# A change to a kernel

A Trainium2 kernel in Tile. Each change is traced through the code before it is run; then its result is given, and at the end why.

## The inputs

From the reference program:

~~~python
kernel_name = 'mk_sandwich_d1_jaxref_r2_a8ec8b'
~~~

The reference program's inputs, by name, type and shape:

~~~text
L0_attn_x: float32 [8, 2048, 512]
L0_attn_Wq: float32 [512, 512]
L0_attn_bq: float32 [512]
L0_attn_Wk: float32 [512, 512]
L0_attn_bk: float32 [512]
L0_attn_Wv: float32 [512, 512]
L0_attn_bv: float32 [512]
L0_attn_Wo: float32 [512, 512]
L0_attn_bo: float32 [512]
L0_ffn_attn_mask: bool [2048, 2048]
L0_ffn_Wg: float32 [512, 16]
L0_ffn_Wq: float32 [16, 512, 64]
L0_ffn_bq: float32 [16, 64]
L0_ffn_Wkv: float32 [16, 512, 128]
L0_ffn_bkv: float32 [16, 128]
L0_ffn_Wo: float32 [16, 64, 512]
L0_ffn_bo: float32 [512]
L0_ffn_ln_g: float32 [512]
L0_ffn_ln_b: float32 [512]
~~~

## The kernel

This version passes the check below.

~~~python
from contextlib import ExitStack
import concourse.bass as bass
import concourse.tile as tile
from concourse import mybir
from concourse._compat import with_exitstack
from concourse.masks import make_identity
F32 = mybir.dt.float32
BF16 = mybir.dt.bfloat16
AF = mybir.ActivationFunctionType
ALU = mybir.AluOpType
AX = mybir.AxisListType
ET = mybir.EngineType
PSUM = bass.MemoryType.PSUM
DRAM = bass.MemoryType.DRAM
EPS = 1e-5
FAR = -(2.0**100)
@with_exitstack
def head_attention_norms(
    ctx: ExitStack,
    tc: tile.TileContext,
    x: bass.AP,
    wqT: bass.AP,
    bq: bass.AP,
    wkT: bass.AP,
    bk: bass.AP,
    wvT: bass.AP,
    bv: bass.AP,
    woT: bass.AP,
    bo: bass.AP,
    ln_g: bass.AP,
    ln_b: bass.AP,
    out: bass.AP,
):
    nc = tc.nc
    NB, S, E = x.shape
    P = 128
    H, D = 16, 32
    assert NB // H == 0, "experts that take tokens"
    EC = E // P
    Q4 = 4
    UT = 512
    UPB = S // UT
    NU = NB * UPB
    NT = Q4 * NU
    SCALE = 1.0 / D**0.5
    const = ctx.enter_context(tc.tile_pool(name="const", bufs=1))
    xpool = ctx.enter_context(tc.tile_pool(name="xpool", bufs=5))
    pool2 = ctx.enter_context(tc.tile_pool(name="pool2", bufs=2))
    epool = ctx.enter_context(tc.tile_pool(name="epool", bufs=2))
    dpool = ctx.enter_context(tc.tile_pool(name="dpool", bufs=4))
    small = ctx.enter_context(tc.tile_pool(name="small", bufs=8))
    dram = ctx.enter_context(tc.tile_pool(name="dram", bufs=2, space=DRAM))
    ps_sc = ctx.enter_context(tc.tile_pool(name="ps_sc", bufs=2, space=PSUM))
    ps_pj = ctx.enter_context(tc.tile_pool(name="ps_pj", bufs=5, space=PSUM))
    ps_av = ctx.enter_context(tc.tile_pool(name="ps_av", bufs=1, space=PSUM))
    ident = const.tile([P, P], F32, name="ident")
    nhalf = const.tile([P, 1], F32, name="nhalf")
    sel = const.tile([P, P // 2, 2], BF16, name="sel")
    far = const.tile([P, 2 * P, 2], BF16, name="far")
    kx = const.tile([P, Q4, H, P], F32, name="kx")
    ex = const.tile([P, H, Q4, 32], F32, name="ex")
    bo3 = const.tile([P, E], BF16, name="bo3")
    ones = const.tile([P, P], BF16, name="ones")
    def make_masks():
        eye = ident[0:2, 0:2].unsqueeze(1)
        nc.vector.memset(sel, 0.0)
        nc.vector.memset(far, 0.0)
        nc.vector.tensor_copy(sel[0:2], eye.to_broadcast([2, P // 2, 2]))
        nc.vector.tensor_scalar(far[0:2], eye.to_broadcast([2, 2 * P, 2]), -1.0, -FAR, ALU.add, ALU.mult)
    weights, row_const, head_bias = {}, {}, {}
    def load_weight(name, src, parts=1):
        w = const.tile([P, EC, E], F32, name="w" + name)
        n = E // parts
        for i in range(parts):
            f = slice(n * i, n * i + n)
            nc.sync.dma_start(w[:, :, f], src.rearrange("(ec p) f -> p ec f", p=P)[:, :, f])
        weights[name] = w
    def load_head_bias(name, b):
        t = const.tile([P, Q4], F32, name="b" + name)
        with nc.allow_non_contiguous_dma(reason="head biases, once"):
            nc.gpsimd.dma_start(t, b.rearrange("(a p) -> p a", p=P))
        head_bias[name] = t
    def load_row(name, b):
        t = const.tile([P, E], F32, name="r" + name)
        nc.sync.dma_start(t, b.unsqueeze(0).to_broadcast([P, E]))
        row_const[name] = t
    def moments(t, name):
        st = small.tile([P, 6], F32, tag="st", name=f"st_{name}")
        mv = small.tile([P, 2], F32, tag="mv", name=f"mv_{name}")
        nc.vector.bn_stats(st, t)
        nc.vector.bn_aggr(mv, st)
        return mv
    def rsqrt(v, name, mul, add):
        rs = small.tile([P, 1], F32, tag="rs", name=f"rs_{name}")
        nc.gpsimd.tensor_scalar(rs, v, mul, add, ALU.mult, ALU.add)
        nc.gpsimd.tensor_tensor(rs, rs, nhalf, ALU.pow)
        return rs
    def centre_output():
        for i in range(Q4 + 1):
            t = weights["o"][:, i, :] if i < Q4 else row_const["o"]
            mv = moments(t, f"wo{i}")
            nc.vector.tensor_scalar(t, t, mv[:, 0:1], None, ALU.subtract)
        left = epool.tile([P, E], F32, tag="vn", name="left")
        part = epool.tile([P, E], BF16, tag="e", name="part")
        nc.vector.memset(ones, 0.0)
        nc.vector.memset(ones[0:3], 1.0)
        nc.vector.memset(bo3, 0.0)
        nc.vector.tensor_copy(left[0:1], row_const["o"][0:1])
        for i in range(3):
            nc.vector.tensor_copy(part[0:1], left[0:1])
            nc.sync.dma_start(bo3[i : i + 1, :], part[0:1])
            if i < 2:
                nc.vector.tensor_tensor(left[0:1], left[0:1], part[0:1], ALU.subtract)
    xs, xrs, xT = {}, {}, {}
    def load_x(t):
        if t < NT:
            xs[t] = xpool.tile([P, E], F32, tag="x", name=f"x_{t}")
            n, s = divmod(P * t, S)
            nc.sync.dma_start(xs[t], x[n, s : s + P, :])
    def stat_x(t):
        if t < NT:
            mv = moments(xs[t], f"x{t}")
            xrs[t] = mv, rsqrt(mv[:, 1:2], f"x{t}", 1.0, EPS)
    def norm_x(t):
        if t < NT:
            mv, rs = xrs.pop(t)
            nc.vector.tensor_scalar(xs[t], xs[t], mv[:, 0:1], rs, ALU.subtract, ALU.mult)
    def turn_x(t):
        if t < NT:
            u, J = divmod(t, Q4)
            if J == 0:
                xT[u] = pool2.tile([P, EC, UT], F32, tag="xT", name=f"xT_{u}")
            ps = ps_pj.tile([P, EC, P], F32, tag="pj", name=f"px_{t}")
            for ec in range(EC):
                nc.tensor.transpose(ps[:, ec, :], xs[t][:, ec * P : (ec + 1) * P], ident)
            del xs[t]
            return lambda: nc.scalar.copy(xT[u][:, :, P * J : P * J + P], ps)
    qd, vd, scratch = {}, {}, {}
    def project_qk(u, name, a):
        ps = ps_pj.tile([P, UT], F32, tag="pj", name=f"p{name}_{u}_{a}")
        for ec in range(EC):
            nc.tensor.matmul(
                ps, lhsT=weights[name][:, ec, P * a : P * a + P], rhs=xT[u][:, ec, :],
                start=(ec == 0), stop=(ec == EC - 1),
            )
        def evict():
            t = epool.tile([P, Q4, P], F32, tag="qk", name=f"{name}e_{u}_{a}", bufs=5)
            src, dst = ps.rearrange("p (J t) -> p J t", J=Q4), t
            if name == "k":
                src = ps.rearrange("p (J b m) -> p J b m", J=Q4, b=2)
                dst = t.rearrange("p J (m b) -> p J b m", b=2)
            nc.scalar.activation(dst, src, AF.Identity, bias=head_bias[name][:, a : a + 1])
            def write():
                if a == 0:
                    scratch[name] = dram.tile([E, UT], F32, tag=name + "s", name=f"{name}s_{u}")
                nc.sync.dma_start(scratch[name][P * a : P * a + P, :], t.rearrange("p J t -> p (J t)"))
            return write
        return evict
    def spread_qk(u, name):
        src = scratch[name].rearrange("(h d) (J t) -> J d h t", d=D, J=Q4)
        if name == "q":
            qd[u] = pool2.tile([P, H, P], F32, tag="qd", name=f"qd_{u}")
        for J in range(Q4):
            d = slice(32 * J, 32 * J + 32)
            nc.sync.dma_start(qd[u][d] if name == "q" else kx[d, J], src[J])
    def project_v(u, J):
        ps = ps_pj.tile([P, E], F32, tag="pj", name=f"pv_{u}_{J}")
        for ec in range(EC):
            nc.tensor.matmul(
                ps, lhsT=xT[u][:, ec, P * J : P * J + P], rhs=weights["v"][:, ec, :],
                start=(ec == 0), stop=(ec == EC - 1),
            )
        def evict():
            t = epool.tile([P, E], F32, tag="vn", name=f"vn_{u}_{J}")
            nc.vector.tensor_tensor(t, ps, row_const["v"], ALU.add)
            def write():
                if J == 0:
                    scratch["v"] = dram.tile([H, P, Q4, D], F32, tag="vs", name=f"vs_{u}")
                dst = scratch["v"][:, :, J, :].rearrange("h t d -> t h d")
                nc.sync.dma_start(dst, t.rearrange("p (h d) -> p h d", h=H))
            return write
        return evict
    def spread_v(u):
        src = scratch["v"].rearrange("h (b i m) J d -> i (h b) (m J d)", b=2, i=Q4)
        vd[u] = pool2.tile([P, 16, Q4, D], F32, tag="vd", name=f"vd_{u}", bufs=1)
        for i in range(Q4):
            nc.sync.dma_start(vd[u][32 * i : 32 * i + 32].rearrange("p m J d -> p (m J d)"), src[i])
    def project(u, item):
        name, i = item
        return project_v(u, i) if name == "v" else project_qk(u, name, i)
    oT, sm = {}, {}
    def scores(u, c):
        ps = ps_sc.tile([P, 4, P], F32, tag="sc", name=f"sc_{u}_{c}")
        nc.tensor.matmul(
            ps.rearrange("p g k -> p (g k)"),
            lhsT=sel.rearrange("a h p -> a (h p)"),
            rhs=far.rearrange("a h p -> a (h p)"),
            start=True, stop=False,
        )
        for rh in range(4):
            for i in range(Q4):
                m = 16 * i + 4 * c + rh
                nc.tensor.matmul(
                    ps[32 * i : 32 * i + 32, rh, :],
                    lhsT=qd[u].rearrange("p h (b m) -> p (h b) m", b=2)[:, :, m],
                    rhs=kx[:, :, :, 2 * m : 2 * m + 2],
                    start=False, stop=(rh == 3),
                    tile_position=(0, 32 * i),
                )
        sm[c] = ps.rearrange("p r (J k) -> p (r J) k", J=Q4)
    def soft_exp(u, c):
        g = sm[c]
        top = small.tile([P, 16], F32, tag="top", name=f"top_{u}_{c}")
        nc.vector.tensor_reduce(top, g, axis=AX.X, op=ALU.max)
        e = epool.tile([P, 16, 32], F32, tag="e", name=f"e_{u}_{c}")
        nc.vector.tensor_tensor(e, g, top.unsqueeze(2).to_broadcast([P, 16, 32]), ALU.subtract)
        nc.scalar.activation(e, e, AF.Exp, scale=SCALE)
        sm[c] = e
    def soft_scale(u, c):
        e = sm[c]
        den = small.tile([P, 16], F32, tag="den", name=f"den_{u}_{c}")
        nc.vector.tensor_reduce(den, e, axis=AX.X, op=ALU.add)
        nc.vector.reciprocal(den, den)
        nc.gpsimd.tensor_tensor(e, e, den.unsqueeze(2).to_broadcast([P, 16, 32]), ALU.mult)
    def soft_turn(u, c):
        e = sm.pop(c)
        t = epool.tile([P, 16, 32], F32, tag="eT", name=f"eT_{u}_{c}")
        nc.vector.transpose(t.rearrange("p g k -> p (g k)"), e.rearrange("p g k -> p (g k)"))
        for i in range(Q4):
            q = slice(32 * i, 32 * i + 32)
            nc.scalar.copy(ex[q, :, i, :], t[q])
    def weigh(u, c):
        ps = ps_av.tile([P, H, 32], F32, tag="av", name=f"av_{u}_{c}")
        for J in range(Q4):
            for rh in range(4):
                o = ps[32 * rh : 32 * rh + 32].rearrange("p h (J b i) -> p J i h b", J=Q4, b=2)
                nc.tensor.matmul(
                    o[:, J],
                    lhsT=vd[u][:, 4 * c + rh, J, :],
                    rhs=ex[:, 4 * rh + J].rearrange("p i k -> p (i k)"),
                    start=True, stop=True,
                    tile_position=(0, 32 * rh),
                )
        if c == 0:
            oT[u] = pool2.tile([P, Q4, Q4, 32, Q4], F32, tag="oT", name=f"oT_{u}")
        nc.scalar.copy(
            oT[u][:, c].rearrange("p k R h -> p k h R"), ps.rearrange("p (k h) R -> p k h R", k=Q4)
        )
    res, rows = {}, {}
    def rows_of(t, u, k):
        n, w = divmod(u, UPB)
        return t[n].rearrange("(h R) e -> R h e", h=H)[32 * w : 32 * w + 32, 4 * k : 4 * k + 4, :]
    def load_r(u, k):
        res[u, k] = dpool.tile([P, E], F32, tag="r", name=f"r_{u}_{k}")
        nc.sync.dma_start(res[u, k], rows_of(x, u, k))
    def bank(u, k):
        return ps_pj.tile([P, E], F32, tag="pj", name=f"pd_{u}_{k}")
    def project_rows(u, k, ps, cs, bias=False):
        for c in cs:
            nc.tensor.matmul(
                ps,
                lhsT=oT[u][:, c, k].rearrange("p R h -> p (R h)"),
                rhs=weights["o"][:, c, :],
                start=(c == 0), stop=(c == Q4 - 1 and not bias),
            )
        if bias:
            nc.tensor.matmul(ps, lhsT=ones, rhs=bo3, start=False, stop=True)
    def rows_sum(u, k, ps, bias):
        a = dpool.tile([P, E], F32, tag="a", name=f"a_{u}_{k}")
        ss = small.tile([P, 1], F32, tag="ss", name=f"ss_{u}_{k}")
        if bias:
            nc.scalar.activation(a, ps, AF.Square, accum_out=ss)
            y = ps
        else:
            nc.vector.tensor_tensor(a, ps, row_const["o"], ALU.add)
            nc.scalar.activation(ps, a, AF.Square, accum_out=ss)
            y = a
        rows[u, k] = a, y, rsqrt(ss, f"d0_{u}_{k}", 1.0 / E, EPS)
    def rows_add(u, k):
        a, y, rs = rows[u, k]
        r = res[u, k]
        nc.vector.scalar_tensor_tensor(r, y, rs, r, ALU.mult, ALU.add)
        mv = moments(r, f"d1_{u}_{k}")
        rows[u, k] = a, mv, rsqrt(mv[:, 1:2], f"d1_{u}_{k}", 1.0 + EPS, EPS * EPS)
    def rows_gain(u, k):
        a, mv, _ = rows[u, k]
        nc.vector.scalar_tensor_tensor(a, res[u, k], mv[:, 0:1], row_const["g"], ALU.subtract, ALU.mult)
    def rows_shift(u, k):
        a, _, rs = rows[u, k]
        nc.vector.scalar_tensor_tensor(a, a, rs, row_const["b"], ALU.mult, ALU.add)
    def rows_stat(u, k):
        a = rows[u, k][0]
        mv = moments(a, f"d2_{u}_{k}")
        rows[u, k] = a, mv, rsqrt(mv[:, 1:2], f"d2_{u}_{k}", 1.0, EPS)
    def rows_end(u, k):
        a, mv, rs = rows.pop((u, k))
        r = res.pop((u, k))
        nm = small.tile([P, 1], F32, tag="nm", name=f"nm_{u}_{k}")
        nc.vector.scalar_tensor_tensor(nm, mv[:, 0:1], -1.0, rs, ALU.mult, ALU.mult)
        nc.scalar.activation(a, a, AF.Identity, bias=nm, scale=rs)
        nc.gpsimd.tensor_tensor(a, a, r, ALU.add)
        return lambda: nc.sync.dma_start(rows_of(out, u, k), a)
    def order(*names):
        return [(name, i) for name in names for i in range(4)]
    B = order("q", "k", "v")
    def do(f, *args):
        if f is not None:
            return f(*args)
    def first_unit():
        make_identity(nc, ident)
        nc.vector.memset(nhalf, -0.5)
        for t in range(4):
            load_x(t)
        load_head_bias("k", bk)
        load_head_bias("q", bq)
        load_weight("k", wkT, parts=4)
        for t in range(4):
            stat_x(t)
            norm_x(t)
            do(turn_x(t))
        load_weight("q", wqT)
        load_x(4)
        load_weight("v", wvT)
        load_row("v", bv)
        make_masks()
        for J in range(Q4):
            nc.vector.memset(kx[:, J], 0.0)
        nc.gpsimd.memset(ex, 0.0)
        load_x(5)
        load_x(6)
        write = None
        for b, item in enumerate(order("k", "q", "v")):
            evict = project(0, item)
            do(write)
            write = evict()
            if b == 1:
                load_weight("o", woT)
            if b == 2:
                for name, src in (("o", bo), ("g", ln_g), ("b", ln_b)):
                    load_row(name, src)
            if b == 4:
                spread_qk(0, "k")
            if b == 8:
                spread_qk(0, "q")
            if b in (5, 7, 9, 11):
                t = 4 + (b - 5) // 2
                stat_x(t)
                norm_x(t)
                do(turn_x(t))
                load_x(t + 3)
        write()
        centre_output()
        load_x(11)
        stat_x(8)
        norm_x(8)
    def step(u, c):
        s = Q4 * u + c
        d = (u - 1, c - 1) if c else (u - 2, 3)
        if d[0] < 0:
            d = None
        scores(u, c)
        if u >= 1:
            load_r(u - 1, c)
        load_x(s + 12)
        if c == 0:
            spread_v(u)
        if d:
            rows_sum(*d, *pending.pop(), False)
        soft_exp(u, c)
        ea = project(u + 1, B[3 * c])
        if d:
            rows_add(*d)
        soft_scale(u, c)
        if d:
            rows_gain(*d)
        wa = ea()
        soft_turn(u, c)
        eb = project(u + 1, B[3 * c + 1])
        wa()
        if c == 3:
            spread_qk(u + 1, "k")
        if d:
            rows_shift(*d)
            rows_stat(*d)
        wb = eb()
        ex_ = turn_x(s + 8)
        do(ex_)
        stat_x(s + 9)
        ec = project(u + 1, B[3 * c + 2])
        wb()
        store = rows_end(*d) if d else None
        norm_x(s + 9)
        wc = ec()
        weigh(u, c)
        wc()
        if c == 1:
            spread_qk(u + 1, "q")
        do(store)
        if u >= 1:
            ps = bank(u - 1, c)
            project_rows(u - 1, c, ps, range(Q4))
            pending.append((ps,))
    def last_unit(u):
        spread_v(u)
        for k in range(Q4):
            load_r(u - 1, k)
        scores(u, 0)
        ds = [(u - 2, 3)] + [(u - 1, k) for k in range(Q4)]
        banks = {}
        def gather(c, ks):
            for k in ks:
                if c == 0:
                    banks[k] = bank(u, k)
                project_rows(u, k, banks[k], (c,), bias=(c == Q4 - 1))
        rows_sum(*ds[0], *pending.pop(), False)
        store = None
        for c in range(Q4):
            d, nxt = ds[c], ds[c + 1]
            soft_exp(u, c)
            if c < Q4 - 1:
                scores(u, c + 1)
            if c:
                store = rows_end(*ds[c - 1])
            rows_add(*d)
            ps = bank(*nxt)
            project_rows(*nxt, ps, range(Q4), bias=True)
            rows_sum(*nxt, ps, True)
            soft_scale(u, c)
            if c:
                store()
                load_r(u, c - 1)
            rows_gain(*d)
            rows_shift(*d)
            if c:
                weigh(u, c - 1)
                gather(c - 1, (0, 1, 2))
            soft_turn(u, c)
            rows_stat(*d)
        rows_add(*ds[4])
        store = rows_end(*ds[3])
        gather(0, (3,))
        gather(1, (3,))
        gather(2, (3,))
        weigh(u, 3)
        store()
        load_r(u, 3)
        rows_gain(*ds[4])
        rows_shift(*ds[4])
        rows_stat(*ds[4])
        gather(3, range(Q4))
        for k in range(Q4):
            if k == 3:
                store = rows_end(*ds[4])
            rows_sum(u, k, banks[k], True)
        for k in range(Q4 + 2):
            if k < Q4:
                rows_add(u, k)
            do(store)
            store = rows_end(u, k - 2) if k >= 2 else None
            if k < Q4:
                rows_gain(u, k)
            if 1 <= k <= Q4:
                rows_shift(u, k - 1)
                rows_stat(u, k - 1)
        store()
    pending = []
    with tc.manual_schedule():
        first_unit()
        for s in range(NT - Q4):
            step(*divmod(s, Q4))
        last_unit(NU - 1)
_SHAPE = (8, 2048, 512)
def kernel(**inputs):
    import numpy as _np
    import concourse.bacc as _bacc
    import concourse.tile as _tile
    from concourse import mybir as _mybir
    from concourse.bass_utils import run_bass_kernel_spmd as _run
    nc = _bacc.Bacc("TRN2", target_bir_lowering=False, num_devices=1)
    arrays, args = {}, []
    def give(name, a):
        a = _np.ascontiguousarray(a)
        arrays[f"in_{name}_dram"] = a
        args.append(nc.dram_tensor(f"in_{name}_dram", a.shape, _mybir.dt.from_np(a.dtype), kind="ExternalInput").ap())
    give("x", inputs["L0_attn_x"])
    for m in "qkvo":
        give(f"w{m}T", _np.asarray(inputs[f"L0_attn_W{m}"]).T)
        give(f"b{m}", inputs[f"L0_attn_b{m}"])
    give("ln_g", inputs["L0_ffn_ln_g"])
    give("ln_b", inputs["L0_ffn_ln_b"])
    args.append(nc.dram_tensor("out_dram", _SHAPE, _mybir.dt.float32, kind="ExternalOutput").ap())
    with _tile.TileContext(nc) as tc:
        head_attention_norms(tc, *args)
    r = _run(nc, [arrays], core_ids=[0])
    return r.results[0]["out_dram"]
~~~

## The check

Each version is built for the chip and then run in the instruction-level simulator with its race detector on. The run must end, and the outputs must be finite and agree with the reference within bounds. A version can fail by a data race, a semaphore race, a deadlock, NaN or inf, wrong values, a read of memory that it has not written, or a refusal by the build. The simulator fills memory that was never written with NaN and refuses most reads of bytes that still belong to an earlier tile. Tile gives a tile its slot at its first write; tiles of one tag take their slots in the order in which the code first writes them, while other ready work may be reordered; a deadlock over slots is found when the kernel is built. The race detector takes semaphore waits and drains, with what follows from them, as order. Queue order serves between TensorE's matmuls and transposes, except in the row-tile case below; on another engine it does not order a compute instruction's write after an earlier compute instruction's read, whatever the distance. It also counts as data races, when nothing orders them, two engines on one PSUM bank and 32-partition quadrant, reads included; two matmuls from different row tiles of one tiling mode into one bank and quadrant; and two Pool instructions in which different Q7 cores both read or both write the same 16 partitions, the cores being counted from each operand's start partition. A wait on an engine's compute instruction covers its earlier compute instructions. Most reads of SBUF or PSUM bytes last written under another tensor's name are refused, padding included.

## Change 1, to the kernel above

~~~diff
--- before.py
+++ after.py
@@ -47,7 +47,7 @@
     xpool = ctx.enter_context(tc.tile_pool(name="xpool", bufs=5))
     pool2 = ctx.enter_context(tc.tile_pool(name="pool2", bufs=2))
     epool = ctx.enter_context(tc.tile_pool(name="epool", bufs=2))
-    dpool = ctx.enter_context(tc.tile_pool(name="dpool", bufs=4))
+    dpool = ctx.enter_context(tc.tile_pool(name="dpool", bufs=3))
     small = ctx.enter_context(tc.tile_pool(name="small", bufs=8))
     dram = ctx.enter_context(tc.tile_pool(name="dram", bufs=2, space=DRAM))
     ps_sc = ctx.enter_context(tc.tile_pool(name="ps_sc", bufs=2, space=PSUM))
@@ -57,7 +57,7 @@
     nhalf = const.tile([P, 1], F32, name="nhalf")
     sel = const.tile([P, P // 2, 2], BF16, name="sel")
     far = const.tile([P, 2 * P, 2], BF16, name="far")
-    kx = const.tile([P, Q4, H, P], F32, name="kx")
+    kx = [const.tile([P, Q4, H, 32], F32, name=f"kx{i}") for i in range(2)]
     ex = const.tile([P, H, Q4, 32], F32, name="ex")
     bo3 = const.tile([P, E], BF16, name="bo3")
     ones = const.tile([P, P], BF16, name="ones")
@@ -147,8 +147,8 @@
             t = epool.tile([P, Q4, P], F32, tag="qk", name=f"{name}e_{u}_{a}", bufs=5)
             src, dst = ps.rearrange("p (J t) -> p J t", J=Q4), t
             if name == "k":
-                src = ps.rearrange("p (J b m) -> p J b m", J=Q4, b=2)
-                dst = t.rearrange("p J (m b) -> p J b m", b=2)
+                src = ps.rearrange("p (g b m) -> p g b m", b=2, m=16)
+                dst = t.rearrange("p J (g m b) -> p (J g) b m", m=16, b=2)
             nc.scalar.activation(dst, src, AF.Identity, bias=head_bias[name][:, a : a + 1])
             def write():
                 if a == 0:
@@ -156,13 +156,13 @@
                 nc.sync.dma_start(scratch[name][P * a : P * a + P, :], t.rearrange("p J t -> p (J t)"))
             return write
         return evict
-    def spread_qk(u, name):
-        src = scratch[name].rearrange("(h d) (J t) -> J d h t", d=D, J=Q4)
+    def spread(u, name, c):
         if name == "q":
-            qd[u] = pool2.tile([P, H, P], F32, tag="qd", name=f"qd_{u}")
+            qd[u, c] = pool2.tile([P, H, 32], F32, tag="qd", name=f"qd_{u}_{c}", bufs=3)
+        src = scratch[name].rearrange("(h d) (J c t) -> c J d h t", d=D, J=Q4, c=Q4)[c]
         for J in range(Q4):
-            d = slice(32 * J, 32 * J + 32)
-            nc.sync.dma_start(qd[u][d] if name == "q" else kx[d, J], src[J])
+            p = slice(32 * J, 32 * J + 32)
+            nc.sync.dma_start(qd[u, c][p] if name == "q" else kx[c % 2][p, J], src[J])
     def project_v(u, J):
         ps = ps_pj.tile([P, E], F32, tag="pj", name=f"pv_{u}_{J}")
         for ec in range(EC):
@@ -180,17 +180,20 @@
                 nc.sync.dma_start(dst, t.rearrange("p (h d) -> p h d", h=H))
             return write
         return evict
-    def spread_v(u):
-        src = scratch["v"].rearrange("h (b i m) J d -> i (h b) (m J d)", b=2, i=Q4)
-        vd[u] = pool2.tile([P, 16, Q4, D], F32, tag="vd", name=f"vd_{u}", bufs=1)
+    def spread_v(u, half):
+        src = scratch["v"].rearrange("h (c b i r) J d -> i b h c (r J d)", c=Q4, b=2, i=Q4)
+        vd[u, half] = pool2.tile([P, 2, 4, Q4, D], F32, tag="vd", name=f"vd_{u}_{half}")
         for i in range(Q4):
-            nc.sync.dma_start(vd[u][32 * i : 32 * i + 32].rearrange("p m J d -> p (m J d)"), src[i])
+            for b in range(2):
+                dst = vd[u, half][32 * i + b : 32 * i + 32 : 2].rearrange("p c r J d -> p c (r J d)")
+                nc.sync.dma_start(dst, src[i, b, :, 2 * half : 2 * half + 2])
     def project(u, item):
         name, i = item
         return project_v(u, i) if name == "v" else project_qk(u, name, i)
     oT, sm = {}, {}
     def scores(u, c):
         ps = ps_sc.tile([P, 4, P], F32, tag="sc", name=f"sc_{u}_{c}")
+        q = qd.pop((u, c)).rearrange("p h (b m) -> p (h b) m", b=2)
         nc.tensor.matmul(
             ps.rearrange("p g k -> p (g k)"),
             lhsT=sel.rearrange("a h p -> a (h p)"),
@@ -199,11 +202,11 @@
         )
         for rh in range(4):
             for i in range(Q4):
-                m = 16 * i + 4 * c + rh
+                m = 4 * i + rh
                 nc.tensor.matmul(
                     ps[32 * i : 32 * i + 32, rh, :],
-                    lhsT=qd[u].rearrange("p h (b m) -> p (h b) m", b=2)[:, :, m],
-                    rhs=kx[:, :, :, 2 * m : 2 * m + 2],
+                    lhsT=q[:, :, m],
+                    rhs=kx[c % 2][:, :, :, 2 * m : 2 * m + 2],
                     start=False, stop=(rh == 3),
                     tile_position=(0, 32 * i),
                 )
@@ -230,44 +233,40 @@
             q = slice(32 * i, 32 * i + 32)
             nc.scalar.copy(ex[q, :, i, :], t[q])
     def weigh(u, c):
-        ps = ps_av.tile([P, H, 32], F32, tag="av", name=f"av_{u}_{c}")
+        ps = ps_av.tile([P, Q4, H, Q4, 2], F32, tag="av", name=f"av_{u}_{c}")
         for J in range(Q4):
             for rh in range(4):
-                o = ps[32 * rh : 32 * rh + 32].rearrange("p h (J b i) -> p J i h b", J=Q4, b=2)
                 nc.tensor.matmul(
-                    o[:, J],
-                    lhsT=vd[u][:, 4 * c + rh, J, :],
+                    ps[32 * rh : 32 * rh + 32, :, :, J, :],
+                    lhsT=vd[u, c // 2][:, c % 2, rh, J, :],
                     rhs=ex[:, 4 * rh + J].rearrange("p i k -> p (i k)"),
                     start=True, stop=True,
                     tile_position=(0, 32 * rh),
                 )
-        if c == 0:
-            oT[u] = pool2.tile([P, Q4, Q4, 32, Q4], F32, tag="oT", name=f"oT_{u}")
-        nc.scalar.copy(
-            oT[u][:, c].rearrange("p k R h -> p k h R"), ps.rearrange("p (k h) R -> p k h R", k=Q4)
-        )
+        t = epool.tile([P, Q4, P], F32, tag="oT", name=f"oT_{u}_{c}")
+        nc.scalar.copy(t, ps.rearrange("p i h J b -> p i (h J b)"))
+        oT[u, c] = t
     res, rows = {}, {}
-    def rows_of(t, u, k):
+    def rows_of(t, u, c):
         n, w = divmod(u, UPB)
-        return t[n].rearrange("(h R) e -> R h e", h=H)[32 * w : 32 * w + 32, 4 * k : 4 * k + 4, :]
-    def load_r(u, k):
-        res[u, k] = dpool.tile([P, E], F32, tag="r", name=f"r_{u}_{k}")
-        nc.sync.dma_start(res[u, k], rows_of(x, u, k))
-    def bank(u, k):
-        return ps_pj.tile([P, E], F32, tag="pj", name=f"pd_{u}_{k}")
-    def project_rows(u, k, ps, cs, bias=False):
-        for c in cs:
+        return t[n].rearrange("(h w J c b) e -> w c h J b e", h=H, w=UPB, J=Q4, c=Q4)[w, c]
+    def load_r(u, c):
+        res[u, c] = dpool.tile([P, E], F32, tag="r", name=f"r_{u}_{c}")
+        nc.sync.dma_start(res[u, c], rows_of(x, u, c))
+    def project_rows(u, c, bias=False):
+        t = oT.pop((u, c))
+        ps = ps_pj.tile([P, E], F32, tag="pj", name=f"pd_{u}_{c}")
+        for i in range(Q4):
             nc.tensor.matmul(
-                ps,
-                lhsT=oT[u][:, c, k].rearrange("p R h -> p (R h)"),
-                rhs=weights["o"][:, c, :],
-                start=(c == 0), stop=(c == Q4 - 1 and not bias),
+                ps, lhsT=t[:, i, :], rhs=weights["o"][:, i, :],
+                start=(i == 0), stop=(i == Q4 - 1 and not bias),
             )
         if bias:
             nc.tensor.matmul(ps, lhsT=ones, rhs=bo3, start=False, stop=True)
-    def rows_sum(u, k, ps, bias):
-        a = dpool.tile([P, E], F32, tag="a", name=f"a_{u}_{k}")
-        ss = small.tile([P, 1], F32, tag="ss", name=f"ss_{u}_{k}")
+        return ps
+    def rows_sum(u, c, ps, bias):
+        a = dpool.tile([P, E], F32, tag="a", name=f"a_{u}_{c}")
+        ss = small.tile([P, 1], F32, tag="ss", name=f"ss_{u}_{c}")
         if bias:
             nc.scalar.activation(a, ps, AF.Square, accum_out=ss)
             y = ps
@@ -275,31 +274,31 @@
             nc.vector.tensor_tensor(a, ps, row_const["o"], ALU.add)
             nc.scalar.activation(ps, a, AF.Square, accum_out=ss)
             y = a
-        rows[u, k] = a, y, rsqrt(ss, f"d0_{u}_{k}", 1.0 / E, EPS)
-    def rows_add(u, k):
-        a, y, rs = rows[u, k]
-        r = res[u, k]
+        rows[u, c] = a, y, rsqrt(ss, f"d0_{u}_{c}", 1.0 / E, EPS)
+    def rows_add(u, c):
+        a, y, rs = rows[u, c]
+        r = res[u, c]
         nc.vector.scalar_tensor_tensor(r, y, rs, r, ALU.mult, ALU.add)
-        mv = moments(r, f"d1_{u}_{k}")
-        rows[u, k] = a, mv, rsqrt(mv[:, 1:2], f"d1_{u}_{k}", 1.0 + EPS, EPS * EPS)
-    def rows_gain(u, k):
-        a, mv, _ = rows[u, k]
-        nc.vector.scalar_tensor_tensor(a, res[u, k], mv[:, 0:1], row_const["g"], ALU.subtract, ALU.mult)
-    def rows_shift(u, k):
-        a, _, rs = rows[u, k]
+        mv = moments(r, f"d1_{u}_{c}")
+        rows[u, c] = a, mv, rsqrt(mv[:, 1:2], f"d1_{u}_{c}", 1.0 + EPS, EPS * EPS)
+    def rows_gain(u, c):
+        a, mv, _ = rows[u, c]
+        nc.vector.scalar_tensor_tensor(a, res[u, c], mv[:, 0:1], row_const["g"], ALU.subtract, ALU.mult)
+    def rows_shift(u, c):
+        a, _, rs = rows[u, c]
         nc.vector.scalar_tensor_tensor(a, a, rs, row_const["b"], ALU.mult, ALU.add)
-    def rows_stat(u, k):
-        a = rows[u, k][0]
-        mv = moments(a, f"d2_{u}_{k}")
-        rows[u, k] = a, mv, rsqrt(mv[:, 1:2], f"d2_{u}_{k}", 1.0, EPS)
-    def rows_end(u, k):
-        a, mv, rs = rows.pop((u, k))
-        r = res.pop((u, k))
-        nm = small.tile([P, 1], F32, tag="nm", name=f"nm_{u}_{k}")
+    def rows_stat(u, c):
+        a = rows[u, c][0]
+        mv = moments(a, f"d2_{u}_{c}")
+        rows[u, c] = a, mv, rsqrt(mv[:, 1:2], f"d2_{u}_{c}", 1.0, EPS)
+    def rows_end(u, c):
+        a, mv, rs = rows.pop((u, c))
+        r = res.pop((u, c))
+        nm = small.tile([P, 1], F32, tag="nm", name=f"nm_{u}_{c}")
         nc.vector.scalar_tensor_tensor(nm, mv[:, 0:1], -1.0, rs, ALU.mult, ALU.mult)
         nc.scalar.activation(a, a, AF.Identity, bias=nm, scale=rs)
         nc.gpsimd.tensor_tensor(a, a, r, ALU.add)
-        return lambda: nc.sync.dma_start(rows_of(out, u, k), a)
+        return lambda: nc.sync.dma_start(rows_of(out, u, c), a)
     def order(*names):
         return [(name, i) for name in names for i in range(4)]
     B = order("q", "k", "v")
@@ -314,8 +313,10 @@
         load_head_bias("k", bk)
         load_head_bias("q", bq)
         load_weight("k", wkT, parts=4)
+        stat_x(0)
         for t in range(4):
-            stat_x(t)
+            if t < 3:
+                stat_x(t + 1)
             norm_x(t)
             do(turn_x(t))
         load_weight("q", wqT)
@@ -323,13 +324,16 @@
         load_weight("v", wvT)
         load_row("v", bv)
         make_masks()
-        for J in range(Q4):
-            nc.vector.memset(kx[:, J], 0.0)
+        for i in range(2):
+            nc.vector.memset(kx[i], 0.0)
         nc.gpsimd.memset(ex, 0.0)
         load_x(5)
         load_x(6)
         write = None
         for b, item in enumerate(order("k", "q", "v")):
+            if b in (4, 6, 8, 10):
+                stat_x(b // 2 + 2)
+                norm_x(b // 2 + 2)
             evict = project(0, item)
             do(write)
             write = evict()
@@ -339,135 +343,103 @@
                 for name, src in (("o", bo), ("g", ln_g), ("b", ln_b)):
                     load_row(name, src)
             if b == 4:
-                spread_qk(0, "k")
+                spread(0, "k", 0)
             if b == 8:
-                spread_qk(0, "q")
+                spread(0, "q", 0)
+                centre_output()
             if b in (5, 7, 9, 11):
                 t = 4 + (b - 5) // 2
-                stat_x(t)
-                norm_x(t)
                 do(turn_x(t))
                 load_x(t + 3)
         write()
-        centre_output()
         load_x(11)
-        stat_x(8)
-        norm_x(8)
-    def step(u, c):
-        s = Q4 * u + c
-        d = (u - 1, c - 1) if c else (u - 2, 3)
-        if d[0] < 0:
-            d = None
+    def step(s):
+        u, c = divmod(s, Q4)
+        d = divmod(s - 1, Q4) if s else None
         scores(u, c)
-        if u >= 1:
-            load_r(u - 1, c)
+        load_r(u, c)
+        if c < 2:
+            spread_v(u, c)
+        if c < Q4 - 1:
+            spread(u, "k", c + 1)
+            spread(u, "q", c + 1)
         load_x(s + 12)
-        if c == 0:
-            spread_v(u)
+        soft_exp(u, c)
+        stat_x(s + 8)
+        soft_scale(u, c)
         if d:
-            rows_sum(*d, *pending.pop(), False)
-        soft_exp(u, c)
+            rows_sum(*d, project_rows(*d), False)
+        soft_turn(u, c)
+        norm_x(s + 8)
         ea = project(u + 1, B[3 * c])
         if d:
             rows_add(*d)
-        soft_scale(u, c)
-        if d:
             rows_gain(*d)
         wa = ea()
-        soft_turn(u, c)
-        eb = project(u + 1, B[3 * c + 1])
-        wa()
-        if c == 3:
-            spread_qk(u + 1, "k")
         if d:
             rows_shift(*d)
             rows_stat(*d)
+        eb = project(u + 1, B[3 * c + 1])
+        wa()
         wb = eb()
         ex_ = turn_x(s + 8)
         do(ex_)
-        stat_x(s + 9)
+        store = rows_end(*d) if d else None
         ec = project(u + 1, B[3 * c + 2])
         wb()
-        store = rows_end(*d) if d else None
-        norm_x(s + 9)
+        if c == 3:
+            spread(u + 1, "k", 0)
+            spread(u + 1, "q", 0)
         wc = ec()
         weigh(u, c)
+        do(store)
         wc()
-        if c == 1:
-            spread_qk(u + 1, "q")
-        do(store)
-        if u >= 1:
-            ps = bank(u - 1, c)
-            project_rows(u - 1, c, ps, range(Q4))
-            pending.append((ps,))
     def last_unit(u):
-        spread_v(u)
-        for k in range(Q4):
-            load_r(u - 1, k)
+        def loads(c):
+            load_r(u, c)
+            if c < 2:
+                spread_v(u, c)
+            if c < Q4 - 1:
+                spread(u, "k", c + 1)
+                spread(u, "q", c + 1)
+        ds = [(u - 1, 3)] + [(u, c) for c in range(Q4)]
+        loads(0)
         scores(u, 0)
-        ds = [(u - 2, 3)] + [(u - 1, k) for k in range(Q4)]
-        banks = {}
-        def gather(c, ks):
-            for k in ks:
-                if c == 0:
-                    banks[k] = bank(u, k)
-                project_rows(u, k, banks[k], (c,), bias=(c == Q4 - 1))
-        rows_sum(*ds[0], *pending.pop(), False)
+        soft_exp(u, 0)
+        rows_sum(*ds[0], project_rows(*ds[0], bias=True), True)
         store = None
         for c in range(Q4):
-            d, nxt = ds[c], ds[c + 1]
-            soft_exp(u, c)
             if c < Q4 - 1:
+                loads(c + 1)
                 scores(u, c + 1)
-            if c:
-                store = rows_end(*ds[c - 1])
+            soft_scale(u, c)
+            if c < Q4 - 1:
+                soft_exp(u, c + 1)
+            d = ds[c - 1] if c else None
+            if d:
+                rows_add(*d)
+            soft_turn(u, c)
+            weigh(u, c)
+            if d:
+                rows_gain(*d)
+                rows_shift(*d)
+                rows_stat(*d)
+            ps = project_rows(u, c, bias=True)
+            rows_sum(u, c, ps, True)
+            do(store)
+            store = rows_end(*d) if d else None
+        for d in ds[3:]:
             rows_add(*d)
-            ps = bank(*nxt)
-            project_rows(*nxt, ps, range(Q4), bias=True)
-            rows_sum(*nxt, ps, True)
-            soft_scale(u, c)
-            if c:
-                store()
-                load_r(u, c - 1)
             rows_gain(*d)
+            do(store)
             rows_shift(*d)
-            if c:
-                weigh(u, c - 1)
-                gather(c - 1, (0, 1, 2))
-            soft_turn(u, c)
             rows_stat(*d)
-        rows_add(*ds[4])
-        store = rows_end(*ds[3])
-        gather(0, (3,))
-        gather(1, (3,))
-        gather(2, (3,))
-        weigh(u, 3)
+            store = rows_end(*d)
         store()
-        load_r(u, 3)
-        rows_gain(*ds[4])
-        rows_shift(*ds[4])
-        rows_stat(*ds[4])
-        gather(3, range(Q4))
-        for k in range(Q4):
-            if k == 3:
-                store = rows_end(*ds[4])
-            rows_sum(u, k, banks[k], True)
-        for k in range(Q4 + 2):
-            if k < Q4:
-                rows_add(u, k)
-            do(store)
-            store = rows_end(u, k - 2) if k >= 2 else None
-            if k < Q4:
-                rows_gain(u, k)
-            if 1 <= k <= Q4:
-                rows_shift(u, k - 1)
-                rows_stat(u, k - 1)
-        store()
-    pending = []
     with tc.manual_schedule():
         first_unit()
         for s in range(NT - Q4):
-            step(*divmod(s, Q4))
+            step(s)
         last_unit(NU - 1)
 _SHAPE = (8, 2048, 512)
 def kernel(**inputs):
~~~

### Trace

1. The diff in order.
- `dpool` goes from `bufs=4` to `bufs=3` (tags `r`, `a`).
- `kx` becomes two tiles of [P, 4, 16, 32].
- `project_qk` stores k in groups of 32 tokens.
- `spread(u, name, c)` loads one chunk, 32 tokens for each of the four J. The `qd` tag has 3 slots of [P, 16, 32].
- `spread_v(u, half)` fills [P, 2, 4, 4, 32] in eight DMAs with partition step 2.
- `scores` uses `m = 4 * i + rh`. `weigh` uses a new PSUM layout, and tag `oT` moves to `epool`.
- `rows_of` and `project_rows` work per chunk c. The helpers rename k to c.
- `first_unit` moves the stats and `centre_output`. `step` and `last_unit` are rewritten, and `pending` is gone.

2. Space. `kx` drops from 32768 to 16384 bytes, `qd` from 16384 to 6144, `oT` from 16384 to 4096, and `vd` stays at 8192. The total shrinks. PSUM stays at 2 + 5 + 1 = 8 banks.

3. Do k and q agree on tokens? The k source splits 512 as (g=16, b=2, m=16) and lands at 32g+2m+b. `spread` takes offset 128J+32c+t. q is read as t = 16b+m, and k columns `2*m : 2*m+2` hold 16b+m. Both are token 128J+32c+16b+4i+rh, so this closes. The `kx` off-diagonal blocks are zeroed by `nc.vector.memset(kx[i], 0.0)` and never overwritten.

4. Does v agree? The v source splits t as (c b i r), so t = 32c+16b+4i+r. The destination `32 * i + b : 32 * i + 32 : 2` gives 16 partitions, 32i+2h+b, the (h b) order of the transposed scores. The step of 2 partitions is in dim 0, where a DMA takes its partition. Shapes 16 x 2 x 512 match on both sides. This closes.

5. `weigh` writes `ps[32rh.., :, :, J, :]`, free dims (i, h, b), 128 columns, equal to rhs (i, k=(h b)). The four J write disjoint columns and each is a complete product, so clearing the bits costs nothing. Chunk i on partition 32rh+d is output column (4i+rh)*32+d, which is row 128i+32rh+d of `weights["o"]`. Output row (h J b) maps to 128h+32w+8J+2c+b, and `rows_of` factors 2048 = 16*4*4*4*2 the same way. The values of a chunk are right if its inputs are.

6. x tiles. `load_x(s + 12)` makes s+8..s+12 live, five slots, and `turn_x(s + 8)` frees one per step. Stats for 4..7 run at b = 4, 6, 8, 10, each before its turn at b = 5, 7, 9, 11. `centre_output` at b = 8 follows the loads of b = 1 and 2. `left` takes the second `vn` slot; `vn_0_0` is stored at b = 9 before `vn_0_1` needs its slot. This closes.

7. Which tile does `spread` read? `src = scratch[name].rearrange(...)` is keyed by name only, while chunks 1 to 3 of unit u are now fetched during steps (u, 0..2). In step (0,0), `spread(0, "q", 1)` precedes the projections, so it reads `qs_0`. Then `ea = project(1, B[0])` and `wa()` run `scratch[name] = dram.tile(...)` for ("q", 0), so `scratch["q"]` is now `qs_1`. Items q0, q1, q2 fill rows 0..383. In step (0,1), `spread(0, "q", 2)` reads `qs_1`, whose rows 384..511 wait for q3, projected later in that step. Heads 12 to 15 are read from DRAM never written, and the rest belongs to the wrong unit.

8. k in the same way: step (0,1) replaces `scratch["k"]` with `ks_1` (k0, k1), and step (0,2) calls `spread(0, "k", 3)` on it with rows 256..511 unwritten. v is safe: its chunks are fetched at c = 0 and 1, and v0 of the next unit is written at c = 2. So q and k are a certain fault at run time, if the build ends.

9. Slots of `dpool` in `step`. Row block s-1 gets its `a` in step s and its store at the end of step s. `r` of s is loaded while s-1 is live. Two slots would serve, so three close here.

10. `last_unit(31)`, tag `a`, 3 slots. (30,2) is stored in step 123. `rows_sum` takes slots for (30,3) before the loop, (31,0) at c=0 and (31,1) at c=1, which fills all three. At c=1 `store = rows_end(*ds[0])` is only made. At c=2 `rows_sum(u, c, ps, True)` makes ACT write `a_31_2`, which needs the slot of `a_30_3`. Its last reader is the store DMA, issued by `do(store)` after that `rows_sum`. Is that alone fatal? The earlier kernel has the same inversion: at k = 3 `a_31_3` needs the slot of `ds[4]`, whose store is coded later. There the store sits alone on the SP queue and can go, so an inversion across engines is not itself a cycle.

11. What stands before this store on SP? At c=2 `loads(3)` issued `load_r(31, 3)`. Tag `r`, 3 slots: (30,3), (31,0), (31,1). (31,2) takes the slot of (30,3), freed by `rows_end(ds[0])` at c=1. (31,3) needs that of (31,0), whose last reader is `nc.gpsimd.tensor_tensor(a, a, r, ALU.add)` in `rows_end(*ds[1])`, at the end of c=2.

12. The chain with engine order as written:
- ACT Square into `a_31_2` waits for the store of (30,3).
- That store stands behind `load_r(31, 3)` on SP.
- The load waits for the Pool add of (31,0).
- The add stands behind `rsqrt(ss, "d0_31_2")` on Pool, which reads the `ss` of the ACT Square. The ACT Identity of `rows_end` stands behind the same Square.

That closes a cycle. With four slots `a_31_2` would find a free one; with three it does not. The kernel runs inside `tc.manual_schedule()`, so the written order per engine is what should be kept. Were SP allowed to take the ready store before the blocked load, the cycle would open.

13. Other places: `qd` with 3 slots holds at most the current chunk and the next. `kx[(c+1) % 2]` was last read by `scores` of c-1. `pj` in the last unit holds at most two `pd` banks. These close.

14. Ranking. Step 12's cycle over `a` and `r` slots is met when the kernel is built, before any simulated instruction. The read of unwritten `qs_1` (step 7) is certain on every schedule but is met only in simulation. The forecast is a deadlock found at build; should the scheduler reorder SP, the read of never-written scratch comes first, showing as such or as NaN.

Verdict before the run: it deadlocks (chance of passing: 2 in 100).

### Result

The version deadlocked.

~~~text
DeadlockException: Deadlock detected!
Tile r_31_3_18213 (needed by I-18214, InstDMACopy from kernel.py::255) is waiting for a slot of tag 'r' of pool 'dpool' (bufs=3); all of that tag's slots are held by r_31_0_17978, r_31_1_18033, r_31_2_18117.
Tile a_31_2_18290 (needed by I-18292, InstActivation from kernel.py::271) is waiting for a slot of tag 'a' of pool 'dpool' (bufs=3); all of that tag's slots are held by a_30_3_18027, a_31_0_18111, a_31_1_18203.
If the tiles on a line above must be live at the same time, raise bufs= for their tag or give some of them another tag.
  line 464, in kernel: with _tile.TileContext(nc) as tc:
~~~

## Trying a fix

Steps 10 to 12 found it: `a_31_2` waits for the store of `a_30_3`, queued behind the load of `r_31_3`, which waits for `r_31_0`. That store must precede both. Steps 7 and 8 name the hidden fault: `scratch` needs the unit in its q and k keys.

~~~diff
--- before.py
+++ after.py
@@ -153,6 +153,6 @@
             def write():
                 if a == 0:
-                    scratch[name] = dram.tile([E, UT], F32, tag=name + "s", name=f"{name}s_{u}")
-                nc.sync.dma_start(scratch[name][P * a : P * a + P, :], t.rearrange("p J t -> p (J t)"))
+                    scratch[name, u] = dram.tile([E, UT], F32, tag=name + "s", name=f"{name}s_{u}")
+                nc.sync.dma_start(scratch[name, u][P * a : P * a + P, :], t.rearrange("p J t -> p (J t)"))
             return write
         return evict
@@ -160,5 +160,5 @@
         if name == "q":
             qd[u, c] = pool2.tile([P, H, 32], F32, tag="qd", name=f"qd_{u}_{c}", bufs=3)
-        src = scratch[name].rearrange("(h d) (J c t) -> c J d h t", d=D, J=Q4, c=Q4)[c]
+        src = scratch[name, u].rearrange("(h d) (J c t) -> c J d h t", d=D, J=Q4, c=Q4)[c]
         for J in range(Q4):
             p = slice(32 * J, 32 * J + 32)
@@ -410,4 +410,5 @@
         store = None
         for c in range(Q4):
+            do(store)
             if c < Q4 - 1:
                 loads(c + 1)
@@ -427,5 +428,4 @@
             ps = project_rows(u, c, bias=True)
             rows_sum(u, c, ps, True)
-            do(store)
             store = rows_end(*d) if d else None
         for d in ds[3:]:
~~~

At c=2 the store of `a_30_3` now precedes `load_r(31, 3)`, so `a_31_2` gets its slot while that load waits, and three slots suffice. With the unit in the key, the q and k scratch of units u and u+1 stay apart; unit u-1 is read out before unit u+1 is written. `load_r(31, 2)` still waits for a later Pool add, but only chunk 3's fetches stand behind it. Remaining risk: the new layouts and strided DMAs have never been simulated. Chance of passing: 85 in 100.

The patched version was refused by the build.

~~~text
ValueError: Unable to balance aps with more than 3 dims for APs r_0_0_433 and in_x_dram with shapes [128, 1, 1, 512] and [16, 4, 2, 512]; aps [[512, 128], [1, 1], [1, 1], [1, 512]] and [[65536, 16], [4096, 4], [512, 2], [1, 512]]
  Generated at kernel.py:255
  line 464, in kernel: with _tile.TileContext(nc) as tc:
~~~

### A second try, on top of the first

The first fault is gone and one that it hid now shows: before, the deadlock was reported first; now the build ends on a transfer's shape. The message names `r_0_0`, loaded by `load_r(0, 0)`. `rows_of` returns (h, J, b, e), 16 x 4 x 2 x 512 with row strides 65536, 4096 and 512 elements. J cannot merge with b: the two rows cover 1024 elements, its step is 4096. The tile's run is 512 elements, so b stays apart from e, as the message shows, and four dims remain where three can be balanced. Change 1's new `rows_of` brought this; before, it gave three. The store in `rows_end` has the same shape. A repair has to take out one dim: fixing b leaves (h, J, e), 16 x 4 x 512, against every second partition, in two transfers. Fixing h would need sixteen.

~~~diff
--- before.py
+++ after.py
@@ -248,10 +248,11 @@
         oT[u, c] = t
     res, rows = {}, {}
-    def rows_of(t, u, c):
+    def rows_of(t, u, c, b):
         n, w = divmod(u, UPB)
-        return t[n].rearrange("(h w J c b) e -> w c h J b e", h=H, w=UPB, J=Q4, c=Q4)[w, c]
+        return t[n].rearrange("(h w J c b) e -> w c b h J e", h=H, w=UPB, J=Q4, c=Q4)[w, c, b]
     def load_r(u, c):
         res[u, c] = dpool.tile([P, E], F32, tag="r", name=f"r_{u}_{c}")
-        nc.sync.dma_start(res[u, c], rows_of(x, u, c))
+        for b in range(2):
+            nc.sync.dma_start(res[u, c][b:P:2], rows_of(x, u, c, b))
     def project_rows(u, c, bias=False):
         t = oT.pop((u, c))
@@ -299,5 +300,8 @@
         nc.scalar.activation(a, a, AF.Identity, bias=nm, scale=rs)
         nc.gpsimd.tensor_tensor(a, a, r, ALU.add)
-        return lambda: nc.sync.dma_start(rows_of(out, u, c), a)
+        def write():
+            for b in range(2):
+                nc.sync.dma_start(rows_of(out, u, c, b), a[b:P:2])
+        return write
     def order(*names):
         return [(name, i) for name in names for i in range(4)]
~~~

Partition 8h+2J+b is the b-th of every two, so `b:P:2` gives 64 partitions in the order (h, J), matching 16 x 4 rows of 512. Three dims balance as 32 x 4 x 512 did before the change. Both transfers keep their places on SP, so the slot order stays. `spread_v` already steps by two partitions with three dims. Risk remains that stepped partitions are refused, or that simulation shows another fault. Chance of passing: 80 in 100.

The patched version passed the check.

The run confirms both patches together, not the `scratch` keys alone, and nothing was run on a chip. The deadlock is cured with `bufs=3`; each load and each store of a row block now takes two transfers. `scratch["v"]` still relies on order. "That store must precede both" is too strong: preceding the load would do. "only chunk 3's fetches stand behind it" is false: the store of `a_30_3` and `load_r(31, 3)` do too. They still go, since the Pool add for which `load_r(31, 2)` waits is coded before them, at the end of c=1.

## Why change 1 failed

A tile gets its slot at its first write, as the check states. A wait for a slot closes a cycle when the releasing instruction stands, on its own queue, behind one that waits, directly or through other waits and queues, for that write's results. Four slots and another order in the tail protected these lines before.

The refusal after the first try has its own rule, given by the build's message: a transfer whose two sides cannot be balanced in three dims is refused. The old `rows_of` left three dims, R, h and e; splitting the rows into h, J and b left four. Fixing b by a loop brings three back.

That each queue keeps its written order under `tc.manual_schedule()` is likely, and the results agree with it.

On a chip. The build stops while the instructions are being ordered, so no program exists and nothing reaches a chip.

The trace in hindsight. The forecast was right. One detail of step 10 is false: in the earlier kernel the store of `ds[4]` is not alone on the sync queue. `load_r(u, 3)` stands before it and waits for the slot of `r_30_3`, but the add that frees that slot, in `rows_end(*ds[4])`, is coded before the Square into `a_31_3`, so both can go and step 10's conclusion holds. Step 12 decided it, resting on steps 10 and 11. The result settles its doubt: the sync queue did not let the ready store pass the blocked load. The fault of steps 7 and 8 was never run by itself, since the build stopped first; the patched version removes it by adding the unit to the keys. The trace missed the refusal over dims: step 5 checked that `rows_of` names the right rows, which holds, but not how many dims the transfer keeps. Step 14 is therefore false in what it puts next: without the deadlock the build would have refused the row transfers, and the read of unwritten scratch would not have been reached.

To carry over. When a change lowers `bufs` or reorders hand-scheduled code, list for each tag the holders at every first write, then check whether the releasing store or add stands, on its own queue, behind something that waits for that write, directly or through other queues. When a change splits or reorders the rows of a transfer, count the dims left on both sides after merging and after the longer last run is cut to the other side's, as b was kept apart from e here.
